# Rescheduling of the layer-norm statistics, edge-slot counting and scatter in the first phase across Vector, Pool, Scalar and Tensor engines, with a deeper own-count buffer

A Trainium2 kernel in raw Bass, reviewed for correctness before it was run.

## The reference

~~~python
import numpy as np
import jax
import jax.numpy as jnp
def _softmax(x, axis=-1):
    return jax.nn.softmax(x, axis=axis)
def _gelu(x):
    return jax.nn.gelu(x, approximate=True)
def _silu(x):
    return jax.nn.silu(x)
def _sigmoid(x):
    return jax.nn.sigmoid(x)
def _layernorm(x, axis=-1, eps=1e-05):
    m = jnp.mean(x, axis=axis, keepdims=True)
    v = jnp.var(x, axis=axis, keepdims=True)
    return (x - m) / jnp.sqrt(v + eps)
def _scatter_add(tgt, idx, src, axis=0):
    return tgt.at[idx].add(src)
def _segment_sum(src, seg, n):
    return jax.ops.segment_sum(src, seg, n)
kernel_name = 'mk_gnn_ffn_d1_gnn_r32_2652e0'
def setup_inputs(seed: int=0):
    np.random.seed(seed)
    _w = jnp.asarray
    def _rec_inputs():
        import jax
        import jax.numpy as jnp
        _gk = jax.random.key(seed)
        x = -0.0003713 + 1 * jax.random.normal(jax.random.fold_in(_gk, 1), (50000, 256), jnp.float32)
        src = jax.random.randint(jax.random.fold_in(_gk, 2), (50000,), 0, 50000, jnp.int32)
        dst = jax.random.randint(jax.random.fold_in(_gk, 3), (50000,), 0, 50000, jnp.int32)
        _o = jnp.argsort(dst, stable=True)
        src = src[_o]
        dst = dst[_o]
        return (x, src, dst)
    x, src, dst = _rec_inputs()
    def _L0_gnn_setup():
        import jax, jax.numpy as jnp
        import numpy as np
        N, E, D_IN, D_OUT = (50000, 50000, 256, 256)
        key = jax.random.key(seed)
        k1, k2, k3, k4, k5, k6 = jax.random.split(key, 6)
        x = jax.random.normal(k1, (N, D_IN), dtype=jnp.float32)
        edge_index = jax.random.randint(k2, (2, E), 0, N, dtype=jnp.int64)
        s = 1.0 / np.sqrt(D_IN)
        W1 = jax.random.uniform(k3, (D_OUT, D_IN), minval=-s, maxval=s, dtype=jnp.float32)
        b1 = jax.random.uniform(k4, (D_OUT,), minval=-s, maxval=s, dtype=jnp.float32)
        W2 = jax.random.uniform(k5, (D_OUT, D_IN), minval=-s, maxval=s, dtype=jnp.float32)
        b2 = jax.random.uniform(k6, (D_OUT,), minval=-s, maxval=s, dtype=jnp.float32)
        return {'x': x, 'W1': W1, 'b1': b1, 'W2': W2, 'b2': b2, 'edge_index': edge_index}
    _L0_gnn_all = _L0_gnn_setup()
    _L0_gnn_in = {k: v for k, v in _L0_gnn_all.items() if k in ('W1', 'b1', 'W2', 'b2')}
    del _L0_gnn_all
    def _L0_ffn_setup():
        import jax, jax.numpy as jnp
        import numpy as np
        B, A = (128, 8)
        IN, OUT = (256, 256)
        SH1, SH2 = (256, 128)
        EH1, EH2 = (128, 64)
        E, TOPK = (4, 2)
        def _shared_mlp(x, W1, b1, W2, b2, W3, b3):
            h = jax.nn.relu(x @ W1 + b1)
            h = jax.nn.relu(h @ W2 + b2)
            return h @ W3 + b3
        def _experts_mlp(x, eW1, eb1, eW2, eb2, eW3, eb3):
            h = jax.nn.relu(jnp.einsum('baf,efh->ebah', x, eW1) + eb1[:, None, None, :])
            h = jax.nn.relu(jnp.einsum('ebah,ehg->ebag', h, eW2) + eb2[:, None, None, :])
            o = jnp.einsum('ebag,ego->ebao', h, eW3) + eb3[:, None, None, :]
            return jnp.moveaxis(o, 0, -1)
        key = jax.random.key(seed)
        ks = jax.random.split(key, 16)
        s = 0.05
        return {'x': jax.random.normal(ks[0], (B, A, IN), jnp.float32), 'sW1': jax.random.normal(ks[1], (IN, SH1), jnp.float32) * s, 'sb1': jnp.zeros((SH1,), jnp.float32), 'sW2': jax.random.normal(ks[2], (SH1, SH2), jnp.float32) * s, 'sb2': jnp.zeros((SH2,), jnp.float32), 'sW3': jax.random.normal(ks[3], (SH2, OUT), jnp.float32) * s, 'sb3': jnp.zeros((OUT,), jnp.float32), 'eW1': jax.random.normal(ks[4], (E, IN, EH1), jnp.float32) * s, 'eb1': jnp.zeros((E, EH1), jnp.float32), 'eW2': jax.random.normal(ks[5], (E, EH1, EH2), jnp.float32) * s, 'eb2': jnp.zeros((E, EH2), jnp.float32), 'eW3': jax.random.normal(ks[6], (E, EH2, OUT), jnp.float32) * s, 'eb3': jnp.zeros((E, OUT), jnp.float32), 'gW': jax.random.normal(ks[7], (IN, E), jnp.float32) * s, 'gb': jnp.zeros((E,), jnp.float32)}
    _L0_ffn_all = _L0_ffn_setup()
    _L0_ffn_in = {k: v for k, v in _L0_ffn_all.items() if k in ('sW1', 'sb1', 'sW2', 'sb2', 'sW3', 'sb3', 'eW1', 'eb1', 'eW2', 'eb2', 'eW3', 'eb3', 'gW', 'gb')}
    del _L0_ffn_all
    return {'x': x, 'src': src, 'dst': dst, 'L0_gnn_W1': _L0_gnn_in['W1'], 'L0_gnn_b1': _L0_gnn_in['b1'], 'L0_gnn_W2': _L0_gnn_in['W2'], 'L0_gnn_b2': _L0_gnn_in['b2'], 'L0_ffn_sW1': _L0_ffn_in['sW1'], 'L0_ffn_sb1': _L0_ffn_in['sb1'], 'L0_ffn_sW2': _L0_ffn_in['sW2'], 'L0_ffn_sb2': _L0_ffn_in['sb2'], 'L0_ffn_sW3': _L0_ffn_in['sW3'], 'L0_ffn_sb3': _L0_ffn_in['sb3'], 'L0_ffn_eW1': _L0_ffn_in['eW1'], 'L0_ffn_eb1': _L0_ffn_in['eb1'], 'L0_ffn_eW2': _L0_ffn_in['eW2'], 'L0_ffn_eb2': _L0_ffn_in['eb2'], 'L0_ffn_eW3': _L0_ffn_in['eW3'], 'L0_ffn_eb3': _L0_ffn_in['eb3'], 'L0_ffn_gW': _L0_ffn_in['gW'], 'L0_ffn_gb': _L0_ffn_in['gb']}
def reference(x, src, dst, L0_gnn_W1, L0_gnn_b1, L0_gnn_W2, L0_gnn_b2, L0_ffn_sW1, L0_ffn_sb1, L0_ffn_sW2, L0_ffn_sb2, L0_ffn_sW3, L0_ffn_sb3, L0_ffn_eW1, L0_ffn_eb1, L0_ffn_eW2, L0_ffn_eb2, L0_ffn_eW3, L0_ffn_eb3, L0_ffn_gW, L0_ffn_gb):
    import jax
    import jax.numpy as jnp
    def _L0_gnn_ref(x, W1, b1, W2, b2, edge_index):
        import jax, jax.numpy as jnp
        import numpy as np
        N, E, D_IN, D_OUT = (50000, 50000, 256, 256)
        dst = edge_index[0]
        nbr = edge_index[1]
        n = x.shape[0]
        agg = jax.ops.segment_sum(x[nbr], dst, num_segments=n)
        cnt = jax.ops.segment_sum(jnp.ones((nbr.shape[0],), x.dtype), dst, num_segments=n)
        mean = agg / jnp.maximum(cnt, 1.0)[:, None]
        return x @ W1.T + b1 + mean @ W2.T + b2
    def _L0_ffn_ref(x, sW1, sb1, sW2, sb2, sW3, sb3, eW1, eb1, eW2, eb2, eW3, eb3, gW, gb):
        import jax, jax.numpy as jnp
        import numpy as np
        B, A = (128, 8)
        IN, OUT = (256, 256)
        SH1, SH2 = (256, 128)
        EH1, EH2 = (128, 64)
        E, TOPK = (4, 2)
        def _shared_mlp(x, W1, b1, W2, b2, W3, b3):
            h = jax.nn.relu(x @ W1 + b1)
            h = jax.nn.relu(h @ W2 + b2)
            return h @ W3 + b3
        def _experts_mlp(x, eW1, eb1, eW2, eb2, eW3, eb3):
            h = jax.nn.relu(jnp.einsum('baf,efh->ebah', x, eW1) + eb1[:, None, None, :])
            h = jax.nn.relu(jnp.einsum('ebah,ehg->ebag', h, eW2) + eb2[:, None, None, :])
            o = jnp.einsum('ebag,ego->ebao', h, eW3) + eb3[:, None, None, :]
            return jnp.moveaxis(o, 0, -1)
        all_out = _experts_mlp(x, eW1, eb1, eW2, eb2, eW3, eb3)
        shared = _shared_mlp(x, sW1, sb1, sW2, sb2, sW3, sb3)
        gates = jax.nn.softmax(x @ gW + gb, axis=-1)
        topv, topi = jax.lax.top_k(gates, TOPK)
        topw = jax.nn.softmax(topv, axis=-1)
        sel = jnp.take_along_axis(all_out, topi[:, :, None, :], axis=-1)
        gated = jnp.sum(sel * topw[:, :, None, :], axis=-1)
        return shared + gated
    edge_index = jnp.stack([src, dst])
    x = x + _L0_gnn_ref(_layernorm(x, axis=-1), L0_gnn_W1, L0_gnn_b1, L0_gnn_W2, L0_gnn_b2, edge_index)
    x = x + _L0_ffn_ref(_layernorm(x, axis=-1)[None], L0_ffn_sW1, L0_ffn_sb1, L0_ffn_sW2, L0_ffn_sb2, L0_ffn_sW3, L0_ffn_sb3, L0_ffn_eW1, L0_ffn_eb1, L0_ffn_eW2, L0_ffn_eb2, L0_ffn_eW3, L0_ffn_eb3, L0_ffn_gW, L0_ffn_gb)[0]
    return x
_drawn_inputs = setup_inputs
def setup_inputs(seed=0):
    import zlib
    import numpy as np
    out = dict(_drawn_inputs(seed))
    spreads = {'L0_ffn_sb1': (0.0, 0.491),
     'L0_ffn_sb2': (0.0, 0.1),
     'L0_ffn_sb3': (0.0, 0.1),
     'L0_ffn_eb1': (0.0, 0.8),
     'L0_ffn_eb2': (0.0, 0.585),
     'L0_ffn_eb3': (0.0, 0.1),
     'L0_ffn_gb': (0.0, 0.431)}
    factors = {}
    for name, (base, spread) in spreads.items():
        noise = np.random.default_rng([zlib.crc32(name.encode()), seed]).standard_normal(out[name].shape)
        drawn = base * np.exp(spread * noise) if base else spread * noise
        out[name] = jnp.asarray(drawn.astype(out[name].dtype))
    for name, factor in factors.items():
        out[name] = (out[name] * factor).astype(out[name].dtype)
    return out
~~~

## The kernel before

This version passed the check below.

Parts that the change does not touch are left out, as marked.

~~~python
from contextlib import ExitStack
import numpy as np
import concourse.bass as bass
from concourse import mybir
F32, F32R, F16, I32 = mybir.dt.float32, mybir.dt.float32r, mybir.dt.float16, mybir.dt.int32
ALU = mybir.AluOpType
ACT = mybir.ActivationFunctionType
AX = mybir.AxisListType
P = 128
N = 50000
E = 50000
D = 256
FT = D // P
GN = 500
NG = N // GN
SP_ = 125
NS = GN // SP_
EQ = 5
CAP = EQ * P
EP = 125
EC = E // EP
CH = 500
CQ = CH // EP
NCH = E // CH
BATCH = 5
BC = BATCH * CQ
HALF = CAP // 2
ROW = 16
NROW = NG * CAP
OUTSIDE = 65536.0
NX = 4
# ... lines 32 to 35 left out
U = 4
DX = D + 2
FILL = 800
NFILL = NROW * ROW // (P * FILL)
SPLIT = (slice(0, 112), slice(112, SP_))
LOAD = 16 * len(SPLIT)
L1_BANKS = (0, 1, 4, 5, 0, 1)
S_ORDER = (2, 3, 0, 1)
PARTS = ((0, 0), (1, 0), (0, 1))
EPS = 1e-5
RND = 12582912.0
MAX_ROUNDS = E // CAP + 1
XB = 6
ZB = 3
CB4 = 4
G_SCAT = 6
G_WTS = 84
NSC = 8
PER_G = 5
WINDOW = ((0, 2), (0, 2), (0, NS), (2, NS), (2, NS))
def build(nc, x, src, dst, w1t, w2t, b12, wl1, bl1, wl2, bl2, wl3, b3, gw, gb,
          ident, iota, codes, selg, tie, out, y_d, z_d, code_d, tab_d, tabx_d,
          agg_x, cnt_x):
    with ExitStack() as ctx:
        def sem(name):
            return ctx.enter_context(nc.semaphore(name))
        def sb(name, shape, dt, c=ctx):
            return c.enter_context(nc.sbuf_tensor(name, shape, dt))
        acc = ctx.enter_context(nc.psum_tensor("acc", [P, 8, 512], F32))
        bank = [acc[:, b] for b in range(8)]
        ident_sb = sb("ident_sb", [P, P], F32)
# ... lines 67 to 93 left out
        with ExitStack() as c1:
            fill = sb("fill", [P, FILL], I32, c1)
            pair = sb("pair", [EP, 2 * EC + ROW], I32, c1)
            idx = sb("idx", [EP, EC], I32, c1)
            gbase = sb("gbase", [EP, EC], F32, c1)
            second = sb("second", [EP, EC], F32, c1)
            code2 = sb("code2", [P, 2], F32, c1)
            zeros16 = sb("zeros16", [NG, CH], F16, c1)
            ones16 = sb("ones16", [NG, 1], F16, c1)
            s_code = sem("codes_ready")
            s_codest = sem("codes_stored")
            with ExitStack() as c0:
# ... lines 106 to 120 left out
                b3_hi = sb("b3_hi", [NB3, D], F32R, c0)
                b3_lo = sb("b3_lo", [NB3, D], F32, c0)
                ei = sb("ei", [NCH, 2, CH], I32, c0)
                sf = sb("sf", [NCH, CH], F32, c0)
                c_t = sb("c_t", [NCH, CH], F32, c0)
                c_g = sb("c_g", [NCH, CH], F32, c0)
                c_l = sb("c_l", [NCH, CH], F32, c0)
                c_p = sb("c_p", [NCH, CH], F32, c0)
                c_s = sb("c_s", [NCH, CH], F32, c0)
                c_h = sb("c_h", [NCH, CH], F32, c0)
                code16 = sb("code16", [NCH, CH], F16, c0)
                flat = sb("flat", [NCH, 4, CH], F32, c0)
                codes_b = sb("codes_b", [NG, 2, CB4 * CH], F16, c0)
                oh16 = sb("oh16", [NG, 2, CH], F16, c0)
                cnt16 = sb("cnt16", [NG, 2, 2, CH], F16, c0)
                own16 = sb("own16", [NG, 3, 2, CH], F16, c0)
                beyond = sb("beyond", [EP, BC], F32, c0)
                start = sb("start", [EP, BC], F32, c0)
                f_max = sb("f_max", [NG, 1], F32, c0)
                over16 = sb("over16", [NG, 1], F16, c0)
                xs = sb("xs", [SP_, XB, NS, D], F32, c0)
                ys = sb("ys", [SP_, ZB, NS, D], F32, c0)
                zs = sb("zs", [SP_, ZB, NS, D], F32, c0)
                xn = sb("xn", [SP_, NS, D], F32, c0)
                xT_hi = sb("xT_hi", [P, 2, FT, GN], F32R, c0)
                xT_lo = sb("xT_lo", [P, 2, FT, GN], F32R, c0)
                a_st = sb("a_st", [SP_, 8, NS, 6], F32, c0)
                a_mv = sb("a_mv", [SP_, 8, NS, 2], F32, c0)
                a_var = sb("a_var", [SP_, 8, NS], F32, c0)
                a_rstd = sb("a_rstd", [SP_, 8, NS], F32, c0)
                a_nb = sb("a_nb", [SP_, 8, NS], F32, c0)
# ... lines 152 to 173 left out
                s_pr = sem("own_counts_ready")
                s_sel = sem("own_counts_gathered")
                s_dec = sem("slot_step")
                s_idx = sem("slots_ready")
# ... lines 178 to 194 left out
                a_z = sem("a_z_ready")
                def chunks_of(g):
                    return range(min(NCH, 5 * g // 4), min(NCH, 5 * (g + 1) // 4))
                def last_chunk(g):
                    return min(NCH, 5 * (g + 1) // 4) - 1
                with nc.Block() as block:
                    @block.sync
                    def _(sp):
# ... lines 203 to 249 left out
                        for g in range(NG):
                            if 6 <= g + 4 < NG and g + 4 >= XB:
                                load_x(g + 4)
                            if blocks < NCH // CB4 and CB4 * (blocks - 1) <= last_chunk(g) + 1:
                                load_codes(blocks)
                                blocks += 1
                        assert blocks == NCH // CB4
                        for h in range(ZB):
                            sp.wait_ge(s_y[h], LOAD * len(range(h, NG, ZB)))
                            sp.wait_ge(s_z[h], LOAD * len(range(h, NG, ZB)))
                    @block.gpsimd
                    def _(pool):
                        pool.wait_ge(s_bs, 3)
                        def rstd(m):
# ... lines 264 to 267 left out
                            pool.tensor_tensor(a_rstd[:, u:u + 2].rearrange("p g s -> p (g s)"),
                                               a_var[:, u:u + 2].rearrange("p g s -> p (g s)"),
                                               half_neg[0:SP_, :], ALU.pow).then_inc(a_rs, 1)
                        def scatter(n):
                            if n == 0:
                                pool.wait_ge(s_filled, 16 * NFILL)
                                pool.wait_ge(s_ev, 4)
                            if n % BC == 0:
                                pool.wait_ge(s_idx, n // BC + 1)
                            if n >= NSC:
                                pool.wait_ge(s_scat[n % NSC], 16 * (n // NSC))
                            pool.indirect_dma_start(
                                out=tab_d,
                                out_offset=bass.IndirectOffsetOnAxis(ap=idx[:, n:n + 1], axis=0),
                                in_=pair[:, 2 * n:2 * n + ROW], in_offset=None,
                                bounds_check=NROW - 1, oob_is_err=False)\
                                .then_inc(s_scat[n % NSC], 16)
                        rstd(0)
                        rstd(1)
                        for g in range(NG):
                            if g % 2 == 0 and g + 4 < NG:
                                rstd(g // 2 + 2)
                            if g >= G_SCAT:
                                n = (g - G_SCAT) * PER_G
                                for e in range(n, min(n + PER_G, EC)):
                                    scatter(e)
                        for h in range(NSC):
                            pool.wait_ge(s_scat[h], 16 * (EC // NSC))
                    @block.vector
                    def _(dve):
                        count = [0]
                        def step(ins):
                            ins.then_inc(s_c, 1)
                            count[0] += 1
                            dve.wait_ge(s_c, count[0])
                        def stats(m):
                            u = 2 * m % 8
                            for g in (2 * m, 2 * m + 1):
                                dve.wait_ge(s_x[g % XB], LOAD * (g // XB + 1))
                                for s in range(NS):
# ... lines 308 to 319 left out
                            dve.tensor_scalar(a_var[:, u:u + 2], a_mv[:, u:u + 2, :, 1], EPS, None,
                                              ALU.add).then_inc(a_varr, 1)
                        def neg_bias(m):
                            u = 2 * m % 8
                            dve.wait_ge(a_rs, m + 1)
# ... lines 325 to 337 left out
                        def count_chunk(k):
                            m = k // CB4
                            row = codes_b[:, m % 2, k % CB4 * CH:(k % CB4 + 1) * CH]
                            if k % CB4 == 0:
                                dve.wait_ge(s_bc[m % 2], 16 * (m // 2 + 1))
                            if k:
                                dve.wait_ge(s_pr, 2 * k)
                            for h in range(2):
                                dve.tensor_scalar(oh16[:, h, :], row, code2[0:NG, h:h + 1], None,
                                                  ALU.is_equal).then_inc(s_soh, 1)
                            for h in range(2):
                                dve.wait_ge(s_soh, 2 * k + h + 1)
                                before = cnt16[:, (k - 1) % 2, h, CH - 1:CH] if k else 0.0
                                if k:
                                    dve.wait_ge(s_sv, 2 * k - 1 + h)
                                dve.tensor_tensor_scan(cnt16[:, k % 2, h, :], oh16[:, h, :],
                                                       zeros16[:], before, ALU.add,
                                                       ALU.add).then_inc(s_sv, 1)
                            if k >= 3:
                                dve.wait_ge(s_sel, k - 2)
                            for h in range(2):
                                dve.wait_ge(s_sv, 2 * k + h + 1)
                                dve.tensor_tensor(own16[:, k % 3, h, :], oh16[:, h, :],
                                                  cnt16[:, k % 2, h, :], ALU.mult).then_inc(s_pr, 1)
                        def slots(b):
                            a = slice(b * BC, (b + 1) * BC)
                            dve.wait_ge(s_sel, BATCH * (b + 1))
                            if b == 0:
                                dve.wait_ge(s_ev, 4)
                            else:
                                dve.wait_ge(s_idx, b)
                            own = bank[6 + b % 2][0:EP, 0:BC]
                            dve.tensor_scalar(beyond[:], own, HALF + 0.5, OUTSIDE, ALU.is_gt,
                                              ALU.mult).then_inc(s_dec, 1)
                            dve.wait_ge(s_dec, 2 * b + 1)
                            dve.tensor_tensor(start[:], beyond[:], gbase[:, a],
                                              ALU.add).then_inc(s_dec, 1)
                            dve.wait_ge(s_dec, 2 * b + 2)
# ... lines 376 to 445 left out
                        dve.wait_ge(s_w12, 16 * 3)
                        dve.tensor_tensor(st_bs[:], st_b[:, 0], st_b[:, 1], ALU.add).then_inc(s_bs, 1)
                        dve.wait_ge(s_bs, 4)
                        dve.memset(two_ones[0:2].bitcast(F32), 1.0).then_inc(s_bs, 1)
                        dve.tensor_copy(st_bh[:], st_bs[:]).then_inc(s_bs, 1)
                        dve.wait_ge(s_bs, 6)
                        dve.tensor_tensor(st_bl[:], st_bs[:], st_bh[:].bitcast(F32),
                                          ALU.subtract).then_inc(s_bs, 1)
                        dve.tensor_copy(bias_r[0:1], st_bh[:].bitcast(F32)).then_inc(s_bs, 1)
                        dve.wait_ge(s_whi, 1)
                        dve.tensor_tensor(w12_hl[:, 1], st_w12[:], w12_hl[:, 0].bitcast(F32),
                                          ALU.subtract).then_inc(s_wlo, 1)
                        stats(0)
                        neg_bias(0)
                        stats(1)
                        low(0)
                        for a in range(2):
                            dve.wait_ge(s_tr, a + 1)
                            got = bank[2 + a][0:EP, 0:EC].rearrange("p (q r) -> p r q", q=CQ)
                            to = pair[:, 0:2 * EC].rearrange("p (r q c) -> p r q c", q=CQ, c=2)
                            if a == 0:
                                dve.tensor_copy(to[:, :, :, 0], got).then_inc(s_ev, 1)
                            else:
                                dve.tensor_copy(to[:, :, :, 1].bitcast(F32), got).then_inc(s_ev, 1)
                        dve.wait_ge(s_c2, 16)
                        done = 0
                        for g in range(NG):
                            if g + 1 < NG:
                                low(g + 1)
                            if g % 2 == 0 and g + 2 < NG:
                                neg_bias(g // 2 + 1)
                            if (done + 1) * BATCH - 1 <= last_chunk(g - 1) and done < NCH // BATCH:
                                slots(done)
                                done += 1
                            for k in chunks_of(g):
                                count_chunk(k)
                            if g % 2 == 0 and g + 4 < NG:
                                stats(g // 2 + 2)
                            if G_WTS <= g < G_WTS + 5:
                                low_weights(g - G_WTS)
                        assert done == NCH // BATCH
                        end = [cnt16[:, (NCH - 1) % 2, h, CH - 1:CH] for h in range(2)]
                        dve.wait_ge(s_sv, 2 * NCH)
                        dve.tensor_tensor(f_max[:], end[0], end[1], ALU.max).then_inc(s_flag, 1)
                        dve.wait_ge(s_flag, 1)
                        dve.tensor_scalar(over16[:], f_max[:], HALF + 0.5, None,
                                          ALU.is_gt).then_inc(s_flag, 1)
                        dve.wait_ge(s_over, 1)
                        step(dve.tensor_scalar(rounds_sb[:], bank[6][0:1, 0:1], 0.5, 1.0, ALU.is_gt,
                                               ALU.add))
                    @block.scalar
                    def _(act):
                        def norm(g):
                            act.wait_ge(a_nbr, g // 2 + 1)
                            if g:
# ... lines 501 to 524 left out
                        act.copy(w12_hl[:, 0], st_w12[:]).then_inc(s_whi, 1)
                        norm(0)
                        high(0)
                        norm(1)
                        for a, to in ((2, gbase), (3, second)):
                            act.wait_ge(s_tr, a + 1)
                            act.copy(to[:].rearrange("p (r q) -> p r q", q=CQ),
                                     bank[2 + a][0:EP, 0:EC].rearrange("p (q r) -> p r q", q=CQ))\
                               .then_inc(s_ev, 1)
                        def store(g, v, rows_, made, stored):
                            act.wait_ge(made, 2 * g + 2)
                            for r in SPLIT:
                                act.dma_start(v[g][r], rows_[r, g % ZB]).then_inc(stored[g % ZB], 16)
                        for g in range(NG):
                            if g:
                                store(g - 1, z_v, zs, a_z, s_z)
                                store(g - 1, y_v, ys, a_y, s_y)
                            if g + 1 < NG:
                                high(g + 1)
                            half_rows(g, 0, zs, 4, s_z, a_z)
                            half_rows(g, 0, ys, 2, s_y, a_y)
                            if g + 2 < NG:
                                norm(g + 2)
                            if G_WTS <= g < G_WTS + 3:
                                high_weights(g - G_WTS)
                            half_rows(g, 1, zs, 4, s_z, a_z)
                            half_rows(g, 1, ys, 2, s_y, a_y)
                        store(NG - 1, z_v, zs, a_z, s_z)
                        store(NG - 1, y_v, ys, a_y, s_y)
                    @block.tensor
                    def _(pe):
                        def transposes(g):
                            pe.wait_ge(a_xn, NS * (g + 1))
                            if g:
                                pe.wait_ge(a_lo, FT * g)
                            for f in range(FT):
                                for s in range(NS):
                                    mm = pe.transpose(bank[f][:, s * SP_:(s + 1) * SP_],
                                                      xn[:, s, f * P:(f + 1) * P],
                                                      ident_sb[0:SP_, 0:SP_])
                                mm.then_inc(a_T, 1)
                        def rows_of(g, s):
                            if g:
# ... lines 568 to 572 left out
                            for b, wt in ((2, slice(0, D)), (4, slice(D, 2 * D))):
# ... lines 574 to 577 left out
                                for a, w in PARTS:
                                    for f in range(FT):
                                        mm = pe.matmul(o, (xT_hi, xT_lo)[a][:, g % 2, f, cols_],
                                                       w12_hl[:, w, f, wt],
                                                       start=b == 4 and n == 0, stop=n == 5)
                                        n += 1
                            mm.then_inc(a_yz, 1)
                        def gather_counts(k):
                            b = k // BATCH
                            pe.wait_ge(s_pr, 2 * (k + 1))
                            if k % BATCH == 0 and b >= 2:
                                pe.wait_ge(s_idx, b - 1)
                            for q in range(CQ):
                                c = k % BATCH * CQ + q
                                o = bank[6 + b % 2][0:EP, c:c + 1]
                                for h in range(2):
                                    mm = pe.matmul(o, own16[:, k % 3, h, q * EP:(q + 1) * EP],
                                                   ones16[:], start=h == 0, stop=h == 1)
                            mm.then_inc(s_sel, 1)
                        pe.wait_ge(s_id, 16)
                        transposes(0)
                        for a in range(4):
                            pe.wait_ge(s_flat, a + 1)
                            for q in range(CQ):
                                mm = pe.transpose(bank[2 + a][0:EP, q * NCH:(q + 1) * NCH],
                                                  flat[:, a, q * EP:(q + 1) * EP],
                                                  ident_sb[0:NCH, 0:NCH])
                            mm.then_inc(s_tr, 1)
                        pe.wait_ge(s_whi, 1)
                        pe.wait_ge(s_wlo, 1)
                        pe.wait_ge(s_bs, 8)
                        pe.wait_ge(s_row, 16)
                        pe.wait_ge(s_one, 1)
                        for g in range(NG):
                            if g + 1 < NG:
                                transposes(g + 1)
                            if g == 0:
                                pe.wait_ge(s_ev, 4)
                            rows_of(g, 0)
                            rows_of(g, 1)
                            if g:
                                for k in chunks_of(g - 1):
                                    gather_counts(k)
                            rows_of(g, 2)
                            rows_of(g, 3)
                        pe.wait_ge(s_idx, NCH // BATCH)
                        pe.wait_ge(s_flag, 2)
                        pe.matmul(bank[6][0:1, 0:1], over16[:], ones16[:], start=True,
                                  stop=True).then_inc(s_over, 1)
            with ExitStack() as cx:
                r_code = sb("r_code", [NG, CH], F16, cx)
                r_oha = sb("r_oha", [NG, CH], F32, cx)
                r_ohb = sb("r_ohb", [NG, CH], F32, cx)
                r_count = sb("r_count", [NG, CH], F32, cx)
                r_carry = sb("r_carry", [NG, 1], F32, cx)
                r_own = sb("r_own", [NG, CH], F32, cx)
                r_high = sb("r_high", [NG, CH], F32, cx)
                r_own_hi = sb("r_own_hi", [NG, CH], F16, cx)
                r_own_lo = sb("r_own_lo", [NG, CH], F16, cx)
                rank_hi = sb("rank_hi", [EP, CQ], F32, cx)
                rank = sb("rank", [EP, EC], F32, cx)
                r_max = sb("r_max", [1, 4], F32, cx)
                rounds2_sb = sb("rounds2_sb", [1, 1], I32, cx)
                t0 = sb("t0", [EP, EC], F32, cx)
                t1 = sb("t1", [EP, EC], F32, cx)
                t2 = sb("t2", [EP, EC], F32, cx)
                first_slot = sb("first_slot", [EP, EC], F32, cx)
                idx_c = sb("idx_c", [EP, BC], I32, cx)
                pair_c = sb("pair_c", [EP, 2 * BC + ROW], I32, cx)
                r_tab = sb("r_tab", [P, EQ, ROW], I32, cx)
                r_rows = sb("r_rows", [P, EQ, D], F32, cx)
# ... lines 649 to 653 left out
                R = {n: sem("more_" + n) for n in
# ... lines 655 to 657 left out
                RS = EQ + 2
                CS = 10
                RR = 4
                NB = EC // BC
                with nc.Block() as block:
                    @block.sync
                    def _(sp):
                        mode = sp.value_load(rounds_sb[0:1, 0:1], min_val=1, max_val=2)
                        with sp.If(mode > 1):
# ... lines 667 to 677 left out
                            sp.wait_ge(R["cleared"], 32 * NG)
                            with sp.Fori(0, NCH) as k:
                                wait_alone(sp, R["counted"], k + 1)
                                sp.dma_start(r_code[:], code_d[bass.ds(k, 1)][0]
# ... lines 682 to 691 left out
                    def _(pool):
                        mode = pool.value_load(rounds_sb[0:1, 0:1], min_val=1, max_val=2)
                        with pool.If(mode > 1):
# ... lines 695 to 698 left out
                            with pool.Fori(0, rounds) as r:
                                wait_alone(pool, R["filled"], r * (16 * NFILL) + 16 * NFILL)
                                wait_alone(pool, R["slots"], r + 1)
                                with pool.Fori(0, NB) as it:
# ... lines 703 to 708 left out
                                    for j in range(BC):
                                        if j and j % 5 == 0:
                                            wait_alone(pool, R["scattered"],
                                                       r * (16 * EC) + it * (16 * BC) + 16 * j)
                                        pool.indirect_dma_start(
                                            out=tabx_d, out_offset=bass.IndirectOffsetOnAxis(
# ... lines 715 to 718 left out
                                    wait_alone(pool, R["scattered"],
                                               r * (16 * EC) + it * (16 * BC) + 16 * BC)
                                with pool.Fori(0, NG) as g:
                                    n = r * NG + g
# ... lines 723 to 740 left out
                    def _(dve):
                        mode = dve.value_load(rounds_sb[0:1, 0:1], min_val=1, max_val=2)
                        with dve.If(mode > 1):
# ... lines 744 to 750 left out
                            dve.nop().then_inc(R["counted"], 1)
                            with dve.Fori(0, NCH) as k:
                                own = [0]
                                def own_step(ins):
# ... lines 755 to 776 left out
                                wait_alone(dve, R["picked"], k + 1)
                                dve.tensor_scalar(rank_hi[:], bank[6][0:EP, 0:CQ], 256.0, -1.0,
                                                  ALU.mult, ALU.add).then_inc(R["ranked"], 1)
                                wait_alone(dve, R["ranked"], k * 2 + 1)
                                dve.tensor_tensor(rank[:, bass.ds(k * CQ, CQ)],
                                                  bank[6][0:EP, CQ:2 * CQ], rank_hi[:],
                                                  ALU.add).then_inc(R["ranked"], 1)
                                wait_alone(dve, R["ranked"], k * 2 + 2)
# ... lines 785 to 849 left out
                    def _(pe):
                        mode = pe.value_load(rounds_sb[0:1, 0:1], min_val=1, max_val=2)
                        with pe.If(mode > 1):
                            with pe.Fori(0, NCH) as k:
                                wait_alone(pe, R["own"], k + 1)
                                for part, t in enumerate((r_own_hi, r_own_lo)):
                                    for q in range(CQ):
                                        c = part * CQ + q
                                        mm = pe.matmul(bank[6][0:EP, c:c + 1],
                                                       t[:, q * EP:(q + 1) * EP], ones16[:],
                                                       start=True, stop=True)
                                mm.then_inc(R["picked"], 1)
                            pe.wait_ge(R["counted"], NCH + 1)
                            pe.transpose(bank[7][0:1, 0:NG], r_carry[:], ident_sb[0:NG, 0:NG])\
                              .then_inc(R["turned"], 1)
# ... lines 865 to 867 left out
                            with pe.Fori(0, rounds) as r:
                                with pe.Fori(0, NG) as g:
                                    wait_alone(pe, R["split"], r * NG + g + 1)
                                    for s in range(NS):
                                        for q in range(EQ):
                                            cols_ = slice(s * SP_, (s + 1) * SP_)
                                            pe.matmul(bank[2 + s][0:SP_, 0:DX], r_oh[:, q, cols_],
                                                      r_hi[:, q, :], start=q == 0, stop=False)
                                            mm = pe.matmul(bank[2 + s][0:SP_, 0:D],
                                                           r_oh[:, q, cols_], r_lo[:, q, :],
                                                           start=False, stop=q == EQ - 1)
                                    mm.then_inc(R["sums"], 1)
        with ExitStack() as c2:
            tab = [sb(f"tab{h}", [P, EQ, ROW], I32, c2) for h in range(2)]
# ... lines 882 to 929 left out
            S = {n: sem(n) for n in names}
            class G:
# ... lines 932 to 940 left out
                def of(self, t):
                    return t[self.at()] if isinstance(self.k, int) else t[bass.ds(self.at(), 1)][0]
                def n(self, per, done=0):
                    return self.k * (U * per) + (self.c * per + done)
                def half(self, per):
                    return self.k * (U // 2 * per) + (self.c // 2 + 1) * per
                def quarter(self, per):
                    return self.k * per + (self.c // U + 1) * per
            def step_tensor(pe, i):
                back, nxt, front = i.exists(), (i + 1).exists(), (i + 2).exists()
                n1, g = i + 1, i + 2
                def layer2(t):
# ... lines 953 to 958 left out
                    for a, w in PARTS:
                        for e in range(2):
                            mm = pe.matmul(bank[t % 2][:, 0:GN], wl2_hl[:, w, 2 * t + e, :],
                                           (h1_hi, h1_lo)[a][:, 2 * t + e, :],
                                           start=n == 0, stop=n == 5)
                            n += 1
                    mm.then_inc(S["l2_done"], 1)
                def sum_edges(k):
                    s = S_ORDER[k]
                    cols_ = slice(s * SP_, (s + 1) * SP_)
                    chunks = [q for q in range(EQ) if WINDOW[q][0] <= s < WINDOW[q][1]]
                    for q in chunks:
                        pe.matmul(bank[2 + s][0:SP_, 0:DX], e_oh[:, q, cols_], e_hi[:, q, :],
                                  start=q == chunks[0], stop=False)
                        mm = pe.matmul(bank[2 + s][0:SP_, 0:D], e_oh[:, q, cols_], e_lo[:, q, :],
                                       start=False, stop=q == chunks[-1])
                    mm.then_inc(S["agg_done"], 1)
                if back:
                    for t in range(H1T):
                        if t == 0 and i.c:
                            pe.wait_ge(S["h2_relu_ready"], i.n(H2T))
                        elif t == 2 and nxt:
                            pe.wait_ge(S["x1_ready"], n1.n(NS, 1))
                        elif t == 3:
# ... lines 983 to 986 left out
                        for a, w in PARTS:
                            for f in range(FT):
                                mm = pe.matmul(bank[L1_BANKS[t]][:, 0:GN],
                                               wl1_hl[:, w, f, t * P:(t + 1) * P],
                                               (x1T_hi, x1T_lo)[a][:, f, :],
                                               start=n == 0, stop=n == 5)
                                n += 1
                        mm.then_inc(S["l1_done"], 1)
                    pe.wait_ge(S["gates_ready"], i.n(1, 1))
                    if i.c:
                        pe.wait_ge(S["out_ready"], i.n(2))
                    for s in range(NS):
                        mm = pe.transpose(bank[6][0:NB3, s * SP_:(s + 1) * SP_], wst[:, s, :],
                                          ident_sb[0:SP_, 0:SP_])
                    mm.then_inc(S["wT_done"], 1)
                    layer2(0)
                    pe.wait_ge(S["wT_ready"], i.n(1, 1))
# ... lines 1004 to 1007 left out
                if nxt:
                    pe.wait_ge(S["x1n_ready"], n1.n(NS, NS))
                    pe.wait_ge(S["x1_ready"], n1.n(NS, NS))
                    for f in range(FT):
                        for s in range(NS):
                            mm = pe.transpose(bank[2 + f][:, s * SP_:(s + 1) * SP_],
                                              x1n_sb[:, s, f * P:(f + 1) * P],
                                              ident_sb[0:SP_, 0:SP_])
                        mm.then_inc(S["x1T_done"], 1)
                if back:
                    layer2(2)
# ... lines 1019 to 1029 left out
                if back:
                    for s in range(NS):
# ... lines 1032 to 1037 left out
                        for t in range(H2T):
                            for a, w in PARTS:
                                mm = pe.matmul(o, (h2_hi, h2_lo)[a][:, t, cols_],
                                               wl3_hl[:, w, t, :], start=False,
                                               stop=n == 3 * H2T - 1)
                                n += 1
                        if s % 2:
                            mm.then_inc(S["l3_done"], 1)
                if nxt:
                    if front:
                        pe.wait_ge(S["x1_ready"], g.n(NS, 2))
                    for s in range(NS):
                        n = 0
                        for part, t in enumerate((x1T_hi, x1T_lo)):
                            for f in range(FT):
                                mm = pe.matmul(bank[5][0:SP_, s * 8:(s + 1) * 8],
                                               t[:, f, s * SP_:(s + 1) * SP_],
                                               gw_hl[:, part, f, :], start=n == 0, stop=n == 3)
                                n += 1
                    mm.then_inc(S["lgN_done"], 1)
            def edges_high(act, g):
                wait_alone(act, s_rows[g.h], g.half(16 * EQ))
# ... lines 1060 to 1062 left out
            def step_scalar(act, i):
# ... lines 1064 to 1073 left out
                def h1_high(t):
                    act.wait_ge(S["h1_relu_ready"], i.n(H1T, t + 1))
                    if t == 0 and i.c:
                        act.wait_ge(S["l2_done"], i.n(H2T))
                    act.copy(h1_hi[:, t, :], h1f[t % NF1][:]).then_inc(S["h1_hi_ready"], 1)
# ... lines 1079 to 1084 left out
                def h2_high(t):
                    if t < 2:
                        act.wait_ge(S["h2_gated"], i.n(2, t + 1))
                    else:
                        act.wait_ge(S["h2_relu_ready"], i.n(H2T, H2T))
                    if i.c and t == 0:
                        act.wait_ge(S["l3_done"], i.n(2))
                    act.copy(h2_hi[:, t, :], h2f[t][:]).then_inc(S["h2_hi_ready"], 1)
# ... lines 1093 to 1122 left out
            NGS = 13
# ... lines 1124 to 1411 left out
def kernel(**inputs):
# ... lines 1413 to 1439 left out
    named = {
# ... lines 1441 to 1447 left out
        "iota": np.tile(np.arange(1, GN + 1), (P, 1)).astype(np.float32),
# ... lines 1449 to 1452 left out
    for name, a in named.items():
        a = _rows(a)
        arrays["in_" + name] = a
        args[name] = nc.dram_tensor("in_" + name, a.shape, mybir.dt.from_np(a.dtype),
                                    kind="ExternalInput").ap()
    out = nc.dram_tensor("out", (N, D), F32, kind="ExternalOutput").ap()
    y_d = nc.dram_tensor("y_d", (N, D), F32, kind="Internal").ap()
    z_d = nc.dram_tensor("z_d", (N, D), F32, kind="Internal").ap()
    code_d = nc.dram_tensor("code_d", (NCH, CH), F16, kind="Internal").ap()
    tab_d = nc.dram_tensor("tab_d", (NROW, ROW), I32, kind="Internal").ap()
    tabx_d = nc.dram_tensor("tabx_d", (NROW, ROW), I32, kind="Internal").ap()
    agg_x = nc.dram_tensor("agg_x", (NG, SP_, NS * D), F32, kind="Internal").ap()
    cnt_x = nc.dram_tensor("cnt_x", (NG, SP_, NS), F32, kind="Internal").ap()
# ... lines 1466 to 1469 left out
~~~

## The change

The change gives the first phase more slack between engines. Layer-norm statistics and negated biases are computed earlier on Vector, and `norm(g + 2)` runs ahead of the row evacuations on Scalar. The matmuls that gather the counts run one group later, backed by an `own16` ring of `OB = 5` chunks, with `slots` and the scatters moved back to match. Pool issues two scatters before each `rstd` and the rest after it, so neither stream waits long on the other.

~~~diff
--- before.py
+++ after.py
@@ -47,9 +47,10 @@
 MAX_ROUNDS = E // CAP + 1
 XB = 6
 ZB = 3
 CB4 = 4
-G_SCAT = 6
+G_SCAT = 8
+OB = 5
 G_WTS = 84
 NSC = 8
 PER_G = 5
 WINDOW = ((0, 2), (0, 2), (0, NS), (2, NS), (2, NS))
@@ -132,9 +133,9 @@
                 flat = sb("flat", [NCH, 4, CH], F32, c0)
                 codes_b = sb("codes_b", [NG, 2, CB4 * CH], F16, c0)
                 oh16 = sb("oh16", [NG, 2, CH], F16, c0)
                 cnt16 = sb("cnt16", [NG, 2, 2, CH], F16, c0)
-                own16 = sb("own16", [NG, 3, 2, CH], F16, c0)
+                own16 = sb("own16", [NG, OB, 2, CH], F16, c0)
                 beyond = sb("beyond", [EP, BC], F32, c0)
                 start = sb("start", [EP, BC], F32, c0)
                 f_max = sb("f_max", [NG, 1], F32, c0)
                 over16 = sb("over16", [NG, 1], F16, c0)
@@ -284,13 +285,16 @@
                                 .then_inc(s_scat[n % NSC], 16)
                         rstd(0)
                         rstd(1)
                         for g in range(NG):
+                            if g >= G_SCAT:
+                                n = (g - G_SCAT) * PER_G
+                                for e in range(n, min(n + 2, EC)):
+                                    scatter(e)
                             if g % 2 == 0 and g + 4 < NG:
                                 rstd(g // 2 + 2)
                             if g >= G_SCAT:
-                                n = (g - G_SCAT) * PER_G
-                                for e in range(n, min(n + PER_G, EC)):
+                                for e in range(n + 2, min(n + PER_G, EC)):
                                     scatter(e)
                         for h in range(NSC):
                             pool.wait_ge(s_scat[h], 16 * (EC // NSC))
                     @block.vector
@@ -352,13 +356,13 @@
                                     dve.wait_ge(s_sv, 2 * k - 1 + h)
                                 dve.tensor_tensor_scan(cnt16[:, k % 2, h, :], oh16[:, h, :],
                                                        zeros16[:], before, ALU.add,
                                                        ALU.add).then_inc(s_sv, 1)
-                            if k >= 3:
-                                dve.wait_ge(s_sel, k - 2)
+                            if k >= OB:
+                                dve.wait_ge(s_sel, k - OB + 1)
                             for h in range(2):
                                 dve.wait_ge(s_sv, 2 * k + h + 1)
-                                dve.tensor_tensor(own16[:, k % 3, h, :], oh16[:, h, :],
+                                dve.tensor_tensor(own16[:, k % OB, h, :], oh16[:, h, :],
                                                   cnt16[:, k % 2, h, :], ALU.mult).then_inc(s_pr, 1)
                         def slots(b):
                             a = slice(b * BC, (b + 1) * BC)
                             dve.wait_ge(s_sel, BATCH * (b + 1))
@@ -457,8 +461,9 @@
                                           ALU.subtract).then_inc(s_wlo, 1)
                         stats(0)
                         neg_bias(0)
                         stats(1)
+                        neg_bias(1)
                         low(0)
                         for a in range(2):
                             dve.wait_ge(s_tr, a + 1)
                             got = bank[2 + a][0:EP, 0:EC].rearrange("p (q r) -> p r q", q=CQ)
@@ -471,17 +476,17 @@
                         done = 0
                         for g in range(NG):
                             if g + 1 < NG:
                                 low(g + 1)
-                            if g % 2 == 0 and g + 2 < NG:
-                                neg_bias(g // 2 + 1)
-                            if (done + 1) * BATCH - 1 <= last_chunk(g - 1) and done < NCH // BATCH:
+                            if g % 2 and g + 3 < NG:
+                                neg_bias((g + 3) // 2)
+                            if g % 2 == 0 and g + 4 < NG:
+                                stats(g // 2 + 2)
+                            if (done + 1) * BATCH - 1 <= last_chunk(g - 3) and done < NCH // BATCH:
                                 slots(done)
                                 done += 1
                             for k in chunks_of(g):
                                 count_chunk(k)
-                            if g % 2 == 0 and g + 4 < NG:
-                                stats(g // 2 + 2)
                             if G_WTS <= g < G_WTS + 5:
                                 low_weights(g - G_WTS)
                         assert done == NCH // BATCH
                         end = [cnt16[:, (NCH - 1) % 2, h, CH - 1:CH] for h in range(2)]
@@ -540,12 +545,12 @@
                                 store(g - 1, z_v, zs, a_z, s_z)
                                 store(g - 1, y_v, ys, a_y, s_y)
                             if g + 1 < NG:
                                 high(g + 1)
+                            if g + 2 < NG:
+                                norm(g + 2)
                             half_rows(g, 0, zs, 4, s_z, a_z)
                             half_rows(g, 0, ys, 2, s_y, a_y)
-                            if g + 2 < NG:
-                                norm(g + 2)
                             if G_WTS <= g < G_WTS + 3:
                                 high_weights(g - G_WTS)
                             half_rows(g, 1, zs, 4, s_z, a_z)
                             half_rows(g, 1, ys, 2, s_y, a_y)
@@ -590,9 +595,9 @@
                             for q in range(CQ):
                                 c = k % BATCH * CQ + q
                                 o = bank[6 + b % 2][0:EP, c:c + 1]
                                 for h in range(2):
-                                    mm = pe.matmul(o, own16[:, k % 3, h, q * EP:(q + 1) * EP],
+                                    mm = pe.matmul(o, own16[:, k % OB, h, q * EP:(q + 1) * EP],
                                                    ones16[:], start=h == 0, stop=h == 1)
                             mm.then_inc(s_sel, 1)
                         pe.wait_ge(s_id, 16)
                         transposes(0)
@@ -614,10 +619,10 @@
                             if g == 0:
                                 pe.wait_ge(s_ev, 4)
                             rows_of(g, 0)
                             rows_of(g, 1)
-                            if g:
-                                for k in chunks_of(g - 1):
+                            if g >= 2:
+                                for k in chunks_of(g - 2):
                                     gather_counts(k)
                             rows_of(g, 2)
                             rows_of(g, 3)
                         pe.wait_ge(s_idx, NCH // BATCH)
~~~

## The check

The check is the build for the chip, then a run in the instruction-level simulator with its race detector on. The run must end, and the outputs must be finite and agree with the reference within bounds. The ways it can end:

A. it passes
B. a data race: two accesses to the same memory (SBUF, PSUM or DRAM) that nothing orders, a PSUM bank conflict among them
C. a semaphore race: a wait that different increments can meet, or an increment or clear that is not ordered with a wait and can change what the wait sees
D. deadlock or hang: instructions wait on each other for ever, whether the build finds the cycle, the simulator stops, or the run times out
E. NaN or inf turns up in an output or on the way
F. wrong values: finite, but they differ from the reference by more than the check allows
G. a read of memory that was never written or still holds another tile's data, or an access out of bounds
H. the build refuses the kernel: no space, an operand or instruction that the hardware rules do not allow, or a check of the builder such as low-precision accumulation
I. the chip stops the program with an error

## The review, before the run

**Own-count ring.** Chunk k writes `own16[:, k % OB]` after `dve.wait_ge(s_sel, k - OB + 1)`. That is k-4, so chunk k-5 has been gathered. Tensor reads with the same `k % OB`. Safe.

**Gather and slots.** Tensor gathers `chunks_of(g - 2)`, so chunk 4 is gathered at g=5. `slots(b)` now runs at Vector g=6+4b, and the last one (b=19) at g=82, so the assert holds. Bank 6+b%2 is reused only after `s_idx >= b-1`, which is `slots(b-2)`, at Vector g=4b-2. Tensor needs it at g=4b+2. Safe.

**Pool.** Scatters start at g=8 with five per group, so 400 are done by g=87 and stay in order. `scatter(20j)` at g=8+4j waits for `slots(j)` at Vector g=6+4j. `rstd(6+2j)` behind it feeds `neg_bias(6+2j)` at Vector g=9+4j. No cycle.

**Scalar.** For even g, `norm(g + 2)` needs `neg_bias(g/2+1)`, which Vector runs at g-1. Its `xn` buffer is free once `transposes(g+1)` is done, and `high(g + 1)` already depends on that. Safe.

**Statistics rings.** There are four pairs of slots. `stats(m)` follows `low(2m-3)`, which is long after `norm(2m-7)`. Safe.

**SBUF.** `own16` grows from 6000 to 10000 bytes per partition. The visible tiles leave room.

**Sync against Vector: the place that deserves the least trust.** The sync loop is unchanged. At step g it issues `load_x(g + 4)`, then possibly `load_codes(blocks)`. `stats(g // 2 + 2)` at even g waits on `s_x` for groups g+4 and g+5. Group g+5 is issued only at sync step g+1.

`codes_b` has two slots of four chunks. Block m overwrites block m-2, so its load must wait until chunk 4(m-1)-1 has been compared. The body of `load_codes` is not shown. However, the earlier version passed the race detector, and no wait on `load_x` could give this ordering. The guard `CB4 * (blocks - 1) <= last_chunk(g) + 1` allows the load at the very step whose `count_chunk` releases it.

The old Vector loop ran `count_chunk` before `stats`, so sync was released before Vector asked for group g+5. The new loop puts `stats` first. With numbers:

- Block 2 is loaded at g=3, because `last_chunk(3)` = 4. That step is odd and has no `stats`, so it is harmless.
- Block 3 needs 8 <= `last_chunk(g) + 1`. `last_chunk(5)` = 6 and `last_chunk(6)` = 35//4-1 = 7, so it is loaded at g=6.
- At sync g=6, `load_x(10)` is issued. `load_codes(3)` then waits for chunk 7, the last user of slot 1 (16 increments of `s_soh`).
- `chunks_of(6)` is {7}, so chunk 7 is counted at Vector g=6.
- At Vector g=6, `stats(5)` now comes first. It waits for groups 10 and 11: `s_x[5] >= LOAD * 2`.
- `load_x(11)` belongs to sync g=7, behind the blocked `load_codes(3)`.

Sync waits for `count_chunk(7)`. Vector waits for `load_x(11)` before it reaches `count_chunk(7)`. Both queues are in order and no other engine loads `xs`, so neither moves. Tensor, Scalar and Pool then run out of work.

The earlier in-loop calls get through. `stats(2)` uses groups 4 and 5, which are loaded before the loop. `stats(3)` needs group 7 and `stats(4)` needs group 9. Sync issues those at steps 3 and 5, with no blocking code load ahead of them.

No unordered access turns up before this point.

Chances: A 4%, B 2%, C 1%, D 90%, E 0.5%, F 1%, G 0.5%, H 1%, I 0%.

Forecast: D

## The result

The version deadlocked.

~~~text
DeadlockException: Deadlock detected!
simulate(): machine quiescent with 25 timeline(s) still parked — deadlock:
  core 0 I-118: parked on SemWait { wait: SyncWait { sync_type: semaphore, id: 126, ant_name: Some("group_onehots_ready"), wait_mode: sem_ge_imm, wait_value: Some(16), wait_reg: None }, receive_overhead_ns: 0 }
  core 0 I-2553: parked on SemWait { wait: SyncWait { sync_type: semaphore, id: 147, ant_name: Some("x_loaded5"), wait_mode: sem_ge_imm, wait_value: Some(64), wait_reg: None }, receive_overhead_ns: 7 }
  core 0 I-2554: parked on DeviceAcquire { device: Engine { engine: DVE, component: WAIT_STAGE }, role: OTHER, parts: DeviceParts { mask: 65535, mode: 0 } }
  core 0 I-2555: parked on DeviceAcquire { device: Engine { engine: DVE, component: WAIT_STAGE }, role: OTHER, parts: DeviceParts { mask: 65535, mode: 0 } }
  core 0 I-2556: parked on DeviceAcquire { device: Engine { engine: DVE, component: WAIT_STAGE }, role: OTHER, parts: DeviceParts { mask: 65535, mode: 0 } }
  core 0 I-2558: parked on DeviceAcquire { device: Engine { engine: DVE, component: WAIT_STAGE }, role: OTHER, parts: DeviceParts { mask: 65535, mode: 0 } }
  core 0 I-449: parked on SemWait { wait: SyncWait { sync_type: semaphore, id: 156, ant_name: Some("a_var_ready"), wait_mode: sem_ge_imm, wait_value: Some(6), wait_reg: None }, receive_overhead_ns: 8 }
  core 0 I-6328: parked on SemWait { wait: SyncWait { sync_type: semaphore, id: 160, ant_name: Some("a_xT_done"), wait_mode: sem_ge_imm, wait_value: Some(19), wait_reg: None }, receive_overhead_ns: 4 }
  core 0 I-9736: parked on DeviceAcquire { device: Engine { engine: PE, component: WAIT_STAGE }, role: OTHER, parts: DeviceParts { mask: 65535, mode: 0 } }
  core 0 I-9736: parked on SemWait { wait: SyncWait { sync_type: semaphore, id: 162, ant_name: Some("a_xT_lo_ready"), wait_mode: sem_ge_imm, wait_value: Some(18), wait_reg: None }, receive_overhead_ns: 29 }
  core 0 I-9737: parked on DeviceAcquire { device: Engine { engine: PE, component: WAIT_STAGE }, role: OTHER, parts: DeviceParts { mask: 65535, mode: 0 } }
  core 0 I-9738: parked on DeviceAcquire { device: Engine { engine: PE, component: WAIT_STAGE }, role: OTHER, parts: DeviceParts { mask: 65535, mode: 0 } }
  core 0 I-9739: parked on DeviceAcquire { device: Engine { engine: PE, component: WAIT_STAGE }, role: OTHER, parts: DeviceParts { mask: 65535, mode: 0 } }
  core 0 I-9740: parked on DeviceAcquire { device: Engine { engine: PE, component: WAIT_STAGE }, role: OTHER, parts: DeviceParts { mask: 65535, mode: 0 } }
[cut]
~~~

## The repair

A later version passed the same check. Against the failing version:

~~~diff
--- before.py
+++ after.py
@@ -43,19 +43,19 @@
 S_ORDER = (2, 3, 0, 1)
 PARTS = ((0, 0), (1, 0), (0, 1))
 EPS = 1e-5
 RND = 12582912.0
 MAX_ROUNDS = E // CAP + 1
 XB = 6
 ZB = 3
 CB4 = 4
 G_SCAT = 8
-OB = 5
+OB = 4
 G_WTS = 84
 NSC = 8
 PER_G = 5
 WINDOW = ((0, 2), (0, 2), (0, NS), (2, NS), (2, NS))
 def build(nc, x, src, dst, w1t, w2t, b12, wl1, bl1, wl2, bl2, wl3, b3, gw, gb,
           ident, iota, codes, selg, tie, out, y_d, z_d, code_d, tab_d, tabx_d,
           agg_x, cnt_x):
     with ExitStack() as ctx:
         def sem(name):
@@ -243,20 +243,20 @@
                         sp.dma_start(st_b3[:], b3).then_inc(s_wl, 16)
                         sp.dma_start(st_sel[:], selg).then_inc(s_wl, 16)
                         sp.dma_start(iota_sb[:], iota).then_inc(s_cst, 16)
                         sp.dma_start(bl1_sb[:], bl1).then_inc(s_cst, 16)
                         sp.dma_start(bl2_sb[:], bl2).then_inc(s_cst, 16)
                         sp.dma_start(gb_sb[:], gb.partition_broadcast(P)).then_inc(s_cst, 16)
                         sp.dma_start(tie_sb[:], tie).then_inc(s_cst, 16)
                         blocks = 2
                         for g in range(NG):
-                            if 6 <= g + 4 < NG and g + 4 >= XB:
-                                load_x(g + 4)
+                            if g + XB < NG:
+                                load_x(g + XB)
                             if blocks < NCH // CB4 and CB4 * (blocks - 1) <= last_chunk(g) + 1:
                                 load_codes(blocks)
                                 blocks += 1
                         assert blocks == NCH // CB4
                         for h in range(ZB):
                             sp.wait_ge(s_y[h], LOAD * len(range(h, NG, ZB)))
                             sp.wait_ge(s_z[h], LOAD * len(range(h, NG, ZB)))
                     @block.gpsimd
                     def _(pool):
~~~

## Which parts matter

Each of these was run through the same check:

- only the part of the repair at lines 52 to 52 (from `OB = 5`) of the failing version: deadlocked, as before
- only the part of the repair at lines 252 to 253 (from `if 6 <= g + 4 < NG and g + 4 >= XB:`) of the failing version: passed the check

## Why

**The fault.** Sync and Vector each run their work in program order. The change moved one Vector call in front of another without moving the Sync work that call depends on.

Sync, unchanged, does this at each step from 2 to 95:

- `load_x(g + 4)`
- then, when the guard `CB4 * (blocks - 1) <= last_chunk(g) + 1` holds, `load_codes(blocks)`

Block 3 needs 8 <= `last_chunk(g) + 1`. `last_chunk(5)` is 6 and `last_chunk(6)` is 35//4-1 = 7, so `load_codes(3)` falls in step 6. Sync's order is therefore `load_x(10)`, `load_codes(3)`, and, in step 7, `load_x(11)`.

`codes_b` has two slots of four chunks, and block 3 overwrites block 1, which holds chunks 4 to 7. The body of `load_codes` is left out, but the tool shows a wait on `group_onehots_ready` for 16. That is two increments for each of eight chunks, so chunk 7 must be compared first.

Vector counts chunk 7 in step 6, since `chunks_of(6)` is {7}. In the failing version the order in that step is `low(7)`, `stats(5)`, `slots(0)`, `count_chunk(7)`. `stats(5)` reads groups 10 and 11. For group 11 it waits on `s_x[5]` for 32 * (11 // 6 + 1) = 64, which is the tool's `x_loaded5` line with value 64.

So Sync waits in `load_codes(3)` for `count_chunk(7)`, which stands behind `stats(5)` on Vector. Vector waits in `stats(5)` for `load_x(11)`, which stands behind `load_codes(3)` on Sync. In the old order `count_chunk(7)` came before `stats(5)`, so Sync was released first.

The other parked waits follow:

- `a_var_ready` 6 fits Pool's `rstd(5)`, which needs the end of `stats(5)`.
- `a_xT_lo_ready` 18 is `transposes(9)`, which needs `low(8)` from Vector's step 7.
- `a_xT_done` 19 is 2 * 9 + 1, which fits Scalar's `high(9)`, behind those transposes.

**The repair.** `load_x(g + XB)` under `if g + XB < NG` cures the fault. Group 11 is now loaded in Sync step 5, ahead of `load_codes(3)` in step 6. This holds for every step. `stats(g // 2 + 2)` needs group g+5 at the latest, issued at Sync step g-1 before any code load of that step. Earlier code loads need only chunks that Vector counts by step g-2. Run alone, this part passed the check.

`OB = 4` has nothing to do with the fault: alone it deadlocked as before, and the other part passes with `OB = 5`. The early `neg_bias`, the early `norm`, the later gather and the split scatter all remain in the passing version.

**Not settled.** The bodies of `load_x` and `load_codes` are not shown; the wait in `load_codes` is inferred from the tool's value 16, and the waits in `load_x` are not known. Putting `stats` back behind `count_chunk` would by the same trace also break this cycle; that was not run. No timing is shown.

## On a chip

The same hang is to be expected on a chip, because both engines take their instructions in order and neither wait can be met; this rests on the code. The Trainium skill's page "Debugging Trainium Hangs" names an unsatisfiable set of semaphore waits as a usual cause of a hang, which would surface as an execution timeout; no chip run is shown.

## The review in hindsight

The review was right, and its trace matches the tool's values. The deciding step was to lay the unchanged Sync loop beside the reordered Vector loop: "The old Vector loop ran `count_chunk` before `stats`, so sync was released before Vector asked for group g+5." It then counted to the first even step with a code load, and predicted both waits. The 16 increments of `s_soh` and `s_x[5] >= LOAD * 2` both appear in the report, the second as 64.

It did not have the body of `load_codes`. It supplied the missing wait from the two-slot `codes_b` and from the fact that the old version passed the race detector, which the value 16 bears out. It also cleared `OB`, and the part runs agree that `OB` is not involved. No real flaw shows in the argument.

## What to carry to other kernels

When work is reordered on one engine, reread the queue that feeds it even if that queue is unchanged. One in-order queue that carries two streams of loads can make each stream wait for the other's buffer release. For each wait that moved earlier, find the producing load and list what stands in front of it; if any of that waits for work now behind the moved wait, the two engines lock. Prefetching further ahead can restore the order, as two more steps did here, while the depth of an unrelated ring made no difference.
